# A change to a kernel

A Trainium2 kernel in raw Bass. Each change is traced through the code before it is run; then its result is given, and at the end why.

## The inputs

The reference program's inputs, by name, type and shape:

~~~text
x: float32 [16, 256, 512]
ctx_2048: float32 [16, 256, 512]
L0_attn_qkv_w: float32 [3072, 512]
L0_attn_qkv_b: float32 [3072]
L0_attn_out_w: float32 [512, 2048]
L0_attn_out_b: float32 [512]
L0_attn_sinks: float32 [32]
L0_xattn_ssm_kernel: float32 [32, 512]
L0_xattn_D: float32 [32]
L0_ffn_factors: float32 [8, 512, 512]
L0_ffn_bias: float32 [512]
~~~

## The kernel

This version passes the check below. Parts that the changes do not touch are left out, as marked.

~~~python
import math
from contextlib import ExitStack
import numpy as np
import concourse.bass as bass
from concourse import mybir
F32 = mybir.dt.float32
I32 = mybir.dt.int32
F32R = mybir.dt.float32r
ALU = mybir.AluOpType
ACT = mybir.ActivationFunctionType
AX = mybir.AxisListType
P = 128
B, T, D = 16, 256, 512
NT = T // P
KD = D // P
HD = 64
NKV, QM = 8, 4
NH = NKV * QM
GS = NKV // 2
GW = (QM + 2) * HD
RW = (QM + 1) * HD
SM_SCALE = 1.0 / math.sqrt(HD)
MASKED = 1.0e30
CHUNK = 2 * (QM + 2) * HD
EPS = 1e-5
SK = P + T
CH, CD = 32, 8
RANK = 8
NPAIR = CD * (CD + 1) // 2
BG = 8
NBG = B // BG
NY = BG * NPAIR
PADW = P + D
def rope_tables():
    theta, scaling, alpha, beta, icl = 150000.0, 32.0, 1.0, 32.0, 256
    half = HD // 2
    freq = theta ** (np.arange(0, HD, 2, dtype=np.float32) / HD)
    conc = 0.1 * math.log(scaling) + 1.0
    low = half * math.log(icl / (beta * 2 * math.pi)) / math.log(theta)
    high = half * math.log(icl / (alpha * 2 * math.pi)) / math.log(theta)
    ramp = np.clip((np.arange(half, dtype=np.float32) - low) / (high - low), 0.0, 1.0)
    mask = 1.0 - ramp
    inv = 1.0 / (scaling * freq) * (1.0 - mask) + 1.0 / freq * mask
    ang = np.outer(np.arange(T, dtype=np.float32), inv)
    cos = (np.cos(ang) * conc).astype(np.float32)
    sin = (np.sin(ang) * conc).astype(np.float32)
    key = np.stack([np.concatenate([cos, cos], axis=1), np.concatenate([-sin, sin], axis=1)], axis=1)
    tab = np.stack([-SM_SCALE * key] * QM + [key], axis=2).astype(np.float32)
    return np.ascontiguousarray(tab.reshape(NT, P, 2 * (QM + 1) * HD).transpose(1, 0, 2))
def score_masks():
    q, k = np.arange(P)[:, None], np.arange(P)[None, :]
    later = np.where(k > q, MASKED, 0.0)
    return np.concatenate([later, np.zeros((P, P)), q > k, q <= k], axis=1).astype(np.float32)
def wait_apart(eng, passed, *waits):
    for s, v in waits:
        if not isinstance(v, int) or v > 0:
            eng.wait_ge(s, v)
    eng.sem_inc(passed, 1)
def attention_part(nc, x, wqkv, bqkv, wout, bout, sinks, rope, masks, ident, factors, ssm_pad, dcoef,
# ... lines 60 to 65 stand in the diff
            return ctx.enter_context(nc.sbuf_tensor(name, shape, dt))
        def ps(name):
            return ctx.enter_context(nc.psum_tensor(name, [P, 512], F32))
        def sem(name):
            return ctx.enter_context(nc.semaphore(name))
        wh = sb("wh", [P, GS, KD, GW], F32R)
        wl = sb("wl", [P, GS, KD, GW], F32R)
        woh = sb("woh", [P, GS, 2, D], F32R)
        wol = sb("wol", [P, GS, 2, D], F32R)
        bias_sb = sb("bias_sb", [P, GS, GW])
        bo_sb = sb("bo_sb", [P, D])
        sink_sb = sb("sink_sb", [P, NH])
        rope_sb = sb("rope_sb", [P, NT, 2, QM + 1, HD])
        mask_sb = sb("mask_sb", [P, 4 * P])
        id_sb = sb("id_sb", [P, P])
        x_in = sb("x_in", [P, NT, D])
        xn = sb("xn", [P, NT, D])
        xTh = sb("xTh", [P, 2, NT, KD, P], F32R)
        xTl = sb("xTl", [P, 2, NT, KD, P], F32R)
        stats = sb("stats", [P, NT, 6])
        mv = sb("mv", [P, NT, 2])
        veps = sb("veps", [P, NT])
        rstd = sb("rstd", [P, NT])
        mhalf = sb("mhalf", [P, NT])
        qk = sb("qk", [P, 2, QM + 1, HD])
        m1 = sb("m1", [P, 2, QM + 1, HD])
        m2 = sb("m2", [P, 2, QM + 1, HD])
        qr = sb("qr", [P, 2, QM + 2, HD])
        vv = sb("vv", [P, NKV, NT, HD])
        qT = sb("qT", [P, 2, 3, T])
        pr = sb("pr", [P, 4, 2, T])
        mx = sb("mx", [P, 4, 2 * NT])
        sk = sb("sk", [P, 4, 2 * NT])
        es = sb("es", [P, 4, 2 * NT])
        ac = sb("ac", [P, 4, 2 * NT])
        pT = sb("pT", [P, 2, 2, SK])
        den = sb("den", [P, 4, 2 * NT])
        rden = sb("rden", [P, 4, 2 * NT])
        oTh = sb("oTh", [P, 4, NT, 2, P], F32R)
        oTl = sb("oTl", [P, 4, NT, 2, P], F32R)
        xb = sb("xb", [P, NT, D])
        x1 = sb("x1", [P, NT, D])
        work = sb("work", [P, 3 * CHUNK])
        x1n = work[:, 0:NT * D].rearrange("p (t d) -> p t d", t=NT)
        x1T = work[:, NT * D:2 * NT * D].rearrange("p (c t) -> p c t", c=KD)
        st2 = sb("st2", [P, NT, 6])
        mv2 = sb("mv2", [P, NT, 2])
        ve2 = sb("ve2", [P, NT])
        rs2 = sb("rs2", [P, NT])
        tap0 = sb("tap0", [CH, 2])
        wP = ps("wP")
        tP = ps("tP")
        sP = ctx.enter_context(nc.psum_tensor("sP", [P, 2, 512], F32))
        pP = ps("pP")
        vP = ps("vP")
        oP = [ps("oP0"), ps("oP1")]
        c_in = sem("c_in")
        id_in = sem("id_in")
        mask_landed = sem("mask_landed")
        passed = sem("passed")
        raw_in = [sem(f"raw_in{i}") for i in range(3)]
        hi_done = sem("hi_done")
        lo_done = sem("lo_done")
        spill = sem("spill")
        w_in = [sem(f"w_in{g}") for g in range(GS)]
        wo_in = [sem(f"wo_in{g}") for g in range(GS)]
        tap_in = sem("tap_in")
        tap_added = sem("tap_added")
        tap_out = sem("tap_out")
        f_in = sem("f_in")
        x_landed = sem("x_landed")
        xb_landed = sem("xb_landed")
        mhalf_set = sem("mhalf_set")
        ln_chain = sem("ln_chain")
        ve_ready = sem("ve_ready")
        rstd_ready = sem("rstd_ready")
        xn_ready = sem("xn_ready")
# ... lines 143 to 148 stand in the diff
        m_ready = sem("m_ready")
        qr_ready = sem("qr_ready")
        qt_done = sem("qt_done")
        qt_evac = sem("qt_evac")
        s_done = sem("s_done")
        masked = sem("masked")
        sk_ready = sem("sk_ready")
        es_ready = sem("es_ready")
        pt_done = sem("pt_done")
        pt_evac = sem("pt_evac")
        pt_masked = sem("pt_masked")
        merged = sem("merged")
        pv_done = sem("pv_done")
        den_ready = sem("den_ready")
        rden_ready = sem("rden_ready")
        pn_ready = sem("pn_ready")
        ot_hi = sem("ot_hi")
        ot_lo = sem("ot_lo")
        out_done = sem("out_done")
        xb_ready = sem("xb_ready")
        x1_ready = sem("x1_ready")
        ln2_chain = sem("ln2_chain")
        ve2_ready = sem("ve2_ready")
        rs2_ready = sem("rs2_ready")
        x1n_ready = sem("x1n_ready")
        x1t_done = sem("x1t_done")
        x1t_evac = sem("x1t_evac")
        x1_stored = sem("x1_stored")
        x1t_stored = sem("x1t_stored")
        block = ctx.enter_context(nc.Block())
        NCONST = 4
        NM, HM = 2 * B // 2, B // 2
        def chunks(gs):
            return [("qkv", g, i) for g in gs for i in range(2)] + [("out", g, i) for g in gs for i in range(2)]
        first_chunks, second_chunks = chunks(range(GS)), chunks(range(GS, NKV))
        NF = len(first_chunks)
        def raw_of(c):
            kind, g, i = c
            if kind == "qkv":
                return wqkv[:, i * 2:i * 2 + 2, g, :], 2 * GW
            return wout[:, 2 * g + i, :], D
        def placed(c, w, wo):
            kind, g, i = c
            if kind == "qkv":
                return w[:, g % GS, i * 2:i * 2 + 2, :].rearrange("p c n -> p (c n)")
            return wo[:, g % GS, i, :]
        FIRST_PEELED = 4
        def first_of(k):
            return range(min(FIRST_PEELED + 2 * k, NF), min(FIRST_PEELED + 2 * k + 2, NF))
        def second_step(n):
            return divmod((NF - FIRST_PEELED) // 2 + n, 16)
        def second_of(number, k):
            return [n for n in range(len(second_chunks)) if second_step(n) == (number, k)]
        def wait(eng, s, value):
            if isinstance(value, int) and value <= 0:
                return
            eng.wait_ge(s, value)
        class Body:
            def __init__(self, m, sweep, number=None):
                self.m, self.sweep, self.number = m, sweep, number
                self.first = number == 0
                self.drain = number == NM
                self.joint = number == HM
            def here(self, p, lag):
                n = p - lag
                return not (self.first and n < 0) and not (self.drain and n >= 0)
            def old_sweep(self):
                return 0 if self.joint else self.sweep
        def bodies(eng, body):
            body(Body(0, 0, 0))
            body(Body(1, 0, 1))
            with eng.Fori(2, HM - 1) as m:
                body(Body(m, 0))
            body(Body(HM - 1, 0, HM - 1))
            body(Body(HM, 1, HM))
            body(Body(HM + 1, 1, HM + 1))
            with eng.Fori(HM + 2, NM - 1) as m:
# ... lines 226 to 233 stand in the diff
        def _(sp):
            sp.dma_start(x_in[:], rows(x, 0)).then_inc(x_landed, 16)
            sp.dma_start(id_sb[:], ident).then_inc(id_in, 16)
            def load_raw(n, c):
                src, width = raw_of(c)
                dst = work[:, (n % 3) * CHUNK:(n % 3) * CHUNK + width]
                if c[0] == "qkv":
                    dst = dst.rearrange("p (c n) -> p c n", c=2)
                sp.dma_start(dst, src).then_inc(raw_in[n % 3], 16)
            for n, c in enumerate(first_chunks):
                if n == 2:
                    sp.dma_start(bias_sb[:].rearrange("p g n -> p (g n)"), bqkv[0:GS * GW].partition_broadcast(P)).then_inc(c_in, 16)
                    sp.dma_start(rope_sb[:].rearrange("p t a m d -> p t (a m d)"), rope).then_inc(c_in, 16)
                if n == 4:
                    sp.dma_start(mask_sb[:], masks).then_inc(mask_landed, 16)
                    sp.dma_start(sink_sb[:], sinks.partition_broadcast(P)).then_inc(c_in, 16)
                    sp.dma_start(bo_sb[:], bout.partition_broadcast(P)).then_inc(c_in, 16)
                if n == 6:
                    sp.wait_ge(xn_ready, 2)
                    sp.dma_start(x_in[:], rows(x, 1)).then_inc(x_landed, 16)
                if n >= 3:
                    sp.wait_ge(lo_done, n - 2)
                load_raw(n, c)
            sp.dma_start(tap0[:, 0:1], ssm_pad[:, P - 1:P], allow_slow_non_contiguous=True).then_inc(tap_in, 16)
# ... lines 258 to 263 stand in the diff
            def split_stores(n):
                kind, g, i = second_chunks[n]
                width = raw_of(second_chunks[n])[1]
                dst = (wq_dram if kind == "qkv" else wo_dram)[g - GS]
                sp.wait_ge(hi_done, NF + n + 1)
                sp.wait_ge(lo_done, NF + n + 1)
                for part in range(2):
                    sp.dma_start(dst[part][:, i * width:(i + 1) * width],
                                 work[:, (part + 1) * CHUNK:(part + 1) * CHUNK + width]).then_inc(spill, 16)
# ... lines 273 to 280 stand in the diff
                        split_stores(n)
# ... lines 282 to 299 stand in the diff
                    if not (y.drain and a == 1):
                        nb = b + 1
                        late = y.old_sweep() == 1
                        if y.joint and a == 1:
                            nb, late = 0, True
# ... lines 305 to 310 stand in the diff
            bodies(sp, body)
            sp.wait_ge(x1_stored, 16 * 2 * B)
            sp.wait_ge(x1t_stored, 16 * B)
            sp.wait_ge(tap_out, 16)
        @block.tensor
        def _(pe):
            pe.wait_ge(id_in, 16)
            def tp_free(y, p, j, slot):
                w = 2 * y.m + p // 4
                r = p % 4
# ... lines 321 to 330 stand in the diff
                        wait(pe, x1t_evac, x1_uses)
                elif slot == "last":
                    pe.wait_ge(qt_evac, q_uses)
                elif slot == "first":
# ... lines 335 to 341 stand in the diff
                else:
                    pe.wait_ge(qt_evac, q_uses)
            def x_transposes(v, j):
                pe.wait_ge(xn_ready, 2 * v + j + 1)
                for c in range(KD):
                    last = pe.transpose(tP[:, c * P:(c + 1) * P], xn[:, j, c * P:(c + 1) * P], id_sb[:])
                last.then_inc(xt_done, 1)
            def qkv(y, p, j):
                h = 16 * y.m + 2 * p + j
# ... lines 351 to 357 stand in the diff
                    pe.wait_ge(w_in[p], 48)
                wait(pe, qk_ready, h)
                wait(pe, v_ready, h)
                steps = [(xTh, wh), (xTl, wh), (xTh, wl)]
                for c in range(KD):
                    for n, (a, w) in enumerate(steps):
                        last = pe.matmul(wP[:, 0:GW], a[:, p // 4, j, c, :], w[:, g, c, :],
                                         start=(c == 0 and n == 0), stop=(c == KD - 1 and n == 2))
                last.then_inc(qkv_done, 1)
            def q_transposes(y, p, j):
                h = 16 * y.m + 2 * (p - 1) + j
                pe.wait_ge(qr_ready, h + 1)
                tp_free(y, p, j, "middle")
                for c in range(3):
                    last = pe.transpose(tP[:, c * P:(c + 1) * P],
                                        qr[:, j, 2 * c:2 * c + 2, :].rearrange("p a d -> p (a d)"), id_sb[:])
                last.then_inc(qt_done, 1)
            def scores(y, p, j):
                h = 16 * y.m + 2 * (p - 2) + j
                s = p % 2
                pe.wait_ge(qt_evac, h - j + 2)
                wait(pe, masked, h)
                for t in range(NT):
                    for a in range(2):
                        r = slice(a * HD, a * HD + HD)
                        k0 = t * P
                        last = pe.matmul(sP[:, a, k0:P + 2 * k0], qT[r, s, j, t * P:(t + 1) * P],
                                         qT[r, s, 2, 0:(t + 1) * P], start=True, stop=True)
                last.then_inc(s_done, 1)
            def p_transposes(y, p, j):
                h = 16 * y.m + 2 * (p - 3) + j
                pe.wait_ge(pn_ready, h + 1)
                wait(pe, pt_masked, h)
                for a in range(2):
                    for t in range(NT):
                        last = pe.transpose(pP[:, (2 * a + t) * P:(2 * a + t + 1) * P],
                                            pr[:, (2 * p + 2 + j) % 4, a, t * P:(t + 1) * P], id_sb[:])
                last.then_inc(pt_done, 1)
            def pv(y, u, j):
                h = 16 * y.m + 2 * u + j
                s = j % 2
                vu = vv[:, u % NKV]
                pe.wait_ge(pt_masked, h + 1)
                pe.wait_ge(v_ready, h - j + 2)
                wait(pe, ot_lo, h)
                for k in range(NT):
                    for a in range(2):
                        last = pe.matmul(vP[a * HD:(a + 1) * HD, k * P:T], vu[:, k, :],
                                         pT[:, s, a, 2 * k * P:2 * P + k * P], start=(k == 0), stop=(k == 1))
                last.then_inc(pv_done, 1)
            def out_projection(y, p, j):
# ... lines 409 to 411 left out
                if y.first:
                    pe.wait_ge(lo_done, 2 * GS + 2 * (p - 5) + 2)
                if y.number == 1 and p == 0:
                    pe.wait_ge(lo_done, NF)
                if y.joint and p >= 5:
                    pe.wait_ge(wo_in[g], 32)
                if y.number == HM + 1 and p == 0:
# ... lines 419 to 422 left out
                for c in range(2):
                    for n, (a, w) in enumerate(steps):
# ... lines 425 to 427 left out
            def x1_transposes(y, p, j):
                pe.wait_ge(x1n_ready, 4 * y.m - 4 + 2 * (p // 4) - 2 * B + j + 1)
                tp_free(y, p, j, "first" if j else "last")
                for c in range(KD):
                    last = pe.transpose(tP[:, c * P:(c + 1) * P], x1n[:, j, c * P:(c + 1) * P], id_sb[:])
                last.then_inc(x1t_done, 1)
            x_transposes(0, 0)
            pe.wait_ge(xt_lo, 1)
            x_transposes(0, 1)
            def body(y):
                for p in range(8):
                    for j in range(2):
                        if y.here(p, 3):
                            p_transposes(y, p, j)
                        if not y.drain:
                            qkv(y, p, j)
                        if p % 4 == 3 and j == 1 and y.old_sweep():
                            x1_transposes(y, p, j)
                        if y.here(p, 1):
                            q_transposes(y, p, j)
                        if y.here(p, 2):
                            scores(y, p, j)
                        if x_next(y, p, j):
                            tp_free(y, p, j, "last")
                            x_transposes(2 * y.m + p // 4 + 1, p % 4 - 1)
                        if p % 4 == 3 and j == 0 and y.old_sweep():
                            x1_transposes(y, p, j)
                        u, jj = (p - 4, 1) if j == 0 else (p - 3, 0)
                        if y.here(u, 0):
                            pv(y, u, jj)
                        if y.here(p, 5):
                            out_projection(y, p, j)
            bodies(pe, body)
        @block.scalar
        def _(act):
            def split_high(n, src, dst):
                act.copy(dst, src).then_inc(hi_done, 1)
            def second_high(n):
                width = raw_of(second_chunks[n])[1]
                act.wait_ge(raw_in[0], 16 * ((NF + 2) // 3 + n + 1))
                wait(act, spill, 32 * n)
                if n == 0:
                    act.wait_ge(lo_done, NF)
                split_high(n, work[:, 0:width], work[:, CHUNK:CHUNK + width].bitcast(F32R))
            def reload(g):
                act.wait_ge(qkv_done, 16 * (HM - 1) + 2 * (4 + g) + 2)
                act.wait_ge(v_ready, 16 * (HM - 1) + 2 * (4 + g) + 2)
                act.wait_ge(spill, 32 * len(second_chunks))
                act.dma_start(wh[:, g].rearrange("p c n -> p (c n)").bitcast(F32), wq_dram[g, 0]).then_inc(w_in[g], 16)
                act.dma_start(wl[:, g].rearrange("p c n -> p (c n)").bitcast(F32), wq_dram[g, 1]).then_inc(w_in[g], 16)
                act.dma_start(bias_sb[:, g], bqkv[(GS + g) * GW:(GS + g + 1) * GW].partition_broadcast(P)).then_inc(w_in[g], 16)
            def reload_out(g):
# ... lines 480 to 488 stand in the diff
                act.wait_ge(qt_done, h + 1)
                wait(act, s_done, h - j - 2)
                act.copy(qT[:, (p - 1) % 2, :, j * P:(j + 1) * P],
                         tP[:, 0:3 * P].rearrange("p (c t) -> p c t", c=3)).then_inc(qt_evac, 1)
            def exps(y, p, j):
                h = 16 * y.m + 2 * (p - 2) + j
                s = (2 * p + j) % 4
                act.wait_ge(masked, h + 1)
                wait(act, den_ready, h - 3)
                for a in range(2):
                    for t in range(NT):
                        cols = slice(t * P, (t + 1) * P)
                        i = 2 * a + t
                        act.activation(pr[:, s, a, cols], pr[:, s, a, cols], ACT.Exp, bias=mx[:, s, i:i + 1],
                                       scale=-1.0, accum_out=ac[:, s, i:i + 1])
                act.wait_ge(sk_ready, h + 1)
                act.activation(es[:, s, :], sk[:, s, :], ACT.Exp).then_inc(es_ready, 1)
            def p_evac(y, p, j):
                h = 16 * y.m + 2 * (p - 3) + j
                act.wait_ge(pt_done, h + 1)
                wait(act, pv_done, h - 1)
                act.copy(pT[:, j, :, 0:P], pP[:].rearrange("p (a k) -> p a k", a=2)[:, :, 0:P]).then_inc(pt_evac, 1)
            def o_high(y, u, j):
                h = 16 * y.m + 2 * u + j
                act.wait_ge(pv_done, h + 1)
                wait(act, out_done, h - j - 6)
                act.copy(oTh[:, u % 4, :, j, :], vP[:, 0:T].rearrange("p (t n) -> p t n", t=NT)).then_inc(ot_hi, 1)
            def x1_evac(y, p, j):
                n = 4 * y.m - 4 + 2 * (p // 4) - 2 * B + j
                act.wait_ge(x1t_done, n + 1)
                wait(act, x1t_stored, 8 * (n - j))
                act.copy(x1T[:, :, j * P:(j + 1) * P], tP[:, 0:D].rearrange("p (c t) -> p c t", c=KD)).then_inc(x1t_evac, 1)
            def first_high(n):
                width = raw_of(first_chunks[n])[1]
                act.wait_ge(raw_in[n % 3], 16 * (n // 3 + 1))
                split_high(n, work[:, (n % 3) * CHUNK:(n % 3) * CHUNK + width], placed(first_chunks[n], wh, woh))
# ... lines 525 to 531 stand in the diff
                        if y.here(p, 3):
                            p_evac(y, p, j)
                        if p % 4 == 3 and j == 1 and y.old_sweep():
                            x1_evac(y, p, j)
# ... lines 536 to 542 stand in the diff
                        if y.here(u, 0):
                            o_high(y, u, jj)
                        if y.here(p, 2):
                            exps(y, p, j)
                        if y.first:
                            for n in first_of(2 * p + j):
                                first_high(n)
                        for n in second_of(y.number, 2 * p + j):
                            second_high(n)
                    if y.number == HM - 1 and p >= 5:
                        reload(p - 5)
                    if y.joint and p == 0:
                        reload(3)
                    if y.joint and 2 <= p < 6:
                        reload_out(p - 2)
            bodies(act, body)
        @block.gpsimd
        def _(pool):
            pool.memset(mhalf[:], -0.5).then_inc(mhalf_set, 1)
            pool.wait_ge(mhalf_set, 1)
            def power(src, dst, ready, done, n):
                pool.wait_ge(ready, n)
                pool.tensor_tensor(dst[:], src[:], mhalf[:], ALU.pow).then_inc(done, 1)
            def cos_sin_parts(y, p, j):
                h = 16 * y.m + 2 * p + j
                pool.wait_ge(qk_ready, h + 1)
                wait(pool, qr_ready, h - 1)
                pool.tensor_tensor(m1[:, j], qk[:, j], rope_sb[:, j, 0], ALU.mult)
                half = HD // 2
                for s in range(2):
                    d, o = s * half, (1 - s) * half
                    last = pool.tensor_tensor(m2[:, j, :, d:d + half], qk[:, j, :, o:o + half],
                                              rope_sb[:, j, 1, :, d:d + half], ALU.mult)
                last.then_inc(m_ready, 1)
            def sinks_shifted(y, p, j):
                h = 16 * y.m + 2 * (p - 2) + j
                s = (2 * p + j) % 4
                sweep = 0 if y.joint and p < 2 else y.sweep
                head = QM * (GS * sweep + (p - 2) % GS) + 2 * j
                pool.wait_ge(masked, h + 1)
                pool.tensor_tensor(sk[:, s, :].rearrange("p (a t) -> p a t", a=2), mx[:, s, :].rearrange("p (a t) -> p a t", a=2),
                                   sink_sb[:, head:head + 2].unsqueeze(2).broadcast_to([P, 2, NT]), ALU.add).then_inc(sk_ready, 1)
            power(veps, rstd, ve_ready, rstd_ready, 1)
            pool.wait_ge(c_in, 16 * NCONST)
            def body(y):
                for p in range(8):
# ... lines 589 to 595 stand in the diff
                        if y.here(p, 2):
                            sinks_shifted(y, p, j)
                    a = p // 4
                    if p % 4 == 3 and not y.old_sweep() and not (y.first and a == 0) and not (y.joint and a == 1):
                        pool.wait_ge(xb_landed, 16 * (2 * y.m + a))
                        for t in range(NT):
                            last = pool.tensor_tensor(xb[:, t, :], xb[:, t, :], bo_sb[:], ALU.add)
                        last.then_inc(xb_ready, 1)
                    if y.first:
                        if p > 0:
                            pool.wait_ge(f_in, 16 * p)
                            pool.dma_start(fsum[:], factors[p], accum_op=ALU.add, max_dma_last_dim=4 * D).then_inc(f_in, 16)
                        else:
                            pool.dma_start(fsum[:], factors[0]).then_inc(f_in, 16)
                    if y.first and p == 7:
                        pool.wait_ge(tap_in, 48)
                        pool.tensor_tensor(tap0[:, 0:1], tap0[:, 0:1], tap0[:, 1:2], ALU.add).then_inc(tap_added, 1)
            bodies(pool, body)
            pool.wait_ge(f_in, 16 * RANK)
        @block.vector
        def _(dve):
            def layernorm_start(src, st, mvv, ve, chain, n, ready):
                for t in range(NT):
                    last = dve.bn_stats(st[:, t, :], src[:, t, :])
                last.then_inc(chain, 1)
                wait_apart(dve, passed, (chain, n + 1))
                for t in range(NT):
                    last = dve.bn_aggr(mvv[:, t, :], st[:, t, :])
                last.then_inc(chain, 1)
                dve.wait_ge(chain, n + 2)
                dve.tensor_scalar(ve[:], mvv[:, :, 1], EPS, None, ALU.add).then_inc(ready, 1)
            def layernorm_end(dst, src, mvv, rs, done):
                for t in range(NT):
                    dve.tensor_scalar(dst[:, t, :], src[:, t, :], mvv[:, t, 0:1], rs[:, t:t + 1],
                                      ALU.subtract, ALU.mult).then_inc(done, 1)
            def ln1_start(v):
                dve.wait_ge(x_landed, 16 * v + 16)
                layernorm_start(x_in, stats, mv, veps, ln_chain, 2 * v, ve_ready)
            def ln1_end(v):
                dve.wait_ge(rstd_ready, v + 1)
                wait(dve, xt_done, 2 * v)
                layernorm_end(xn, x_in, mv, rstd, xn_ready)
            def x_low(v, s, j):
                dve.wait_ge(xt_hi, 2 * v + j + 1)
                wait(dve, qkv_done, 8 * v - 8)
                dve.tensor_tensor(xTl[:, s, j].rearrange("p c t -> p (c t)"), tP[:, 0:D],
                                  xTh[:, s, j].rearrange("p c t -> p (c t)").bitcast(F32), ALU.subtract).then_inc(xt_lo, 1)
            def o_low(y, u, j):
                h = 16 * y.m + 2 * u + j
                dve.wait_ge(ot_hi, h + 1)
                dve.tensor_tensor(oTl[:, u % 4, :, j, :], vP[:, 0:T].rearrange("p (t n) -> p t n", t=NT),
                                  oTh[:, u % 4, :, j, :].bitcast(F32), ALU.subtract).then_inc(ot_lo, 1)
            def qkv_evac(y, p, j):
                h = 16 * y.m + 2 * p + j
                g = p % GS
                dve.wait_ge(qkv_done, h + 1)
                wait(dve, m_ready, h - 1)
                if y.joint and p < GS:
# ... lines 654 to 702 left out
            def residual(y, a, t):
# ... lines 704 to 706 left out
                    dve.wait_ge(xb_landed, 16 * v + 16)
                else:
                    dve.wait_ge(xb_ready, v + 1)
                dve.wait_ge(out_done, 8 * v + 7 + t)
                wait(dve, x1_stored, 16 * v)
                dve.tensor_tensor(x1[:, t, :], oP[t][:], xb[:, t, :], ALU.add).then_inc(x1_ready, 1)
                if late and t == NT - 1:
                    dve.wait_ge(x1_ready, 2 * v + 2)
                    layernorm_start(x1, st2, mv2, ve2, ln2_chain, 2 * (v - B), ve2_ready)
            def ln2_end(y, a):
                v = 2 * y.m - 2 + a - B
                dve.wait_ge(rs2_ready, v + 1)
                wait(dve, x1t_done, 2 * v)
                layernorm_end(x1n, x1, mv2, rs2, x1n_ready)
            dve.wait_ge(mhalf_set, 1)
            ln1_start(0)
            ln1_end(0)
            def first_low(n):
                c = first_chunks[n]
                width = raw_of(c)[1]
                dve.wait_ge(hi_done, n + 1)
                dve.tensor_tensor(placed(c, wl, wol), work[:, (n % 3) * CHUNK:(n % 3) * CHUNK + width],
                                  placed(c, wh, woh).bitcast(F32), ALU.subtract).then_inc(lo_done, 1)
            for n in range(FIRST_PEELED):
                first_low(n)
                if n < NT:
                    x_low(0, 0, n)
            dve.wait_ge(c_in, 16 * NCONST)
            def second_low(n):
                width = raw_of(second_chunks[n])[1]
                dve.wait_ge(hi_done, NF + n + 1)
                dve.tensor_tensor(work[:, 2 * CHUNK:2 * CHUNK + width].bitcast(F32R), work[:, 0:width],
                                  work[:, CHUNK:CHUNK + width], ALU.subtract).then_inc(lo_done, 1)
            def body(y):
                for p in range(8):
                    for j in range(2):
                        u, jj = (p - 1, 1) if j == 0 else (p, 0)
                        if y.here(u, 0):
                            rotate(y, u, jj)
                        u, jj = (p - 3, 1) if j == 0 else (p - 2, 0)
                        if y.here(u, 0):
                            divide(y, u, jj)
                        if y.here(p, 3):
                            mask_transposed(y, p, j)
                        if not y.drain:
                            qkv_evac(y, p, j)
                        if y.here(p, 2):
                            mask_min(y, p, j)
                        if x_next(y, p, j):
                            x_low(2 * y.m + p // 4 + 1, (p // 4 + 1) % 2, p % 4 - 1)
# ... lines 757 to 763 stand in the diff
                                ln1_end(2 * y.m + p // 4 + 1)
                        if not y.first:
                            if p % 4 == j ^ 1 and p % 4 < 2:
                                residual(y, p // 4, 1 - j)
                            if p % 4 == 1 and j == 1 and y.old_sweep():
                                ln2_end(y, p // 4)
                        if y.first:
                            for n in first_of(2 * p + j):
                                first_low(n)
                        for n in second_of(y.number, 2 * p + j):
                            second_low(n)
            bodies(dve, body)
def conv_part(nc, ctx_in, pad_dram, q2_dram, big):
    with ExitStack() as ctx:
        def sb(name, shape):
            return ctx.enter_context(nc.sbuf_tensor(name, shape, F32))
        def sem(name):
            return ctx.enter_context(nc.semaphore(name))
        kk = sb("kk", [P, 2, KD, 12, BG])
        tap = sb("tap", [P, 2, D])
        kv = sb("kv", [P, 2, KD, NY])
        qs = sb("qs", [P, 2, KD, 12, BG])
        terms = sb("terms", [P, 2, KD, 5 * 8 * BG])
        res = sb("res", [P, 2, KD, CD * BG])
        y = ctx.enter_context(nc.psum_tensor("y", [P, 2, KD, 512], F32))
        conv_passed = sem("conv_passed")
        q_landed = [sem(f"q_landed{g}") for g in range(NBG)]
        kk_landed = [sem(f"kk_landed{i}") for i in range(2)]
        tap_landed = [sem(f"tap_landed{i}") for i in range(2)]
        kv_ready = sem("kv_ready")
        qs_ready = sem("qs_ready")
        conv_done = sem("conv_done")
        terms_ready = sem("terms_ready")
        three_added = sem("three_added")
        two_added = sem("two_added")
        one_added = sem("one_added")
        res_ready = sem("res_ready")
        res_placed = sem("res_placed")
        block = ctx.enter_context(nc.Block())
        def units(eng, body):
            for bg in range(NBG):
                base = bg * CH
                if bg == 0:
                    body(0, 0, bg, 0)
                    body(1, 1, bg, 1)
                with eng.Fori(1 if bg == 0 else 0, CH // 2) as i:
                    for s in range(2):
                        body(base + 2 * i + s, 2 * i + s, bg, s)
        def wait(eng, s, value):
            if isinstance(value, int) and value <= 0:
                return
            eng.wait_ge(s, value)
# ... lines 816 to 843 left out
        def _(act):
# ... lines 845 to 853 left out
            for bg in range(NBG):
                base = bg * CH
                fetch(base, 0, bg, 0)
                if bg == 0:
                    for b in range(BG, B):
# ... lines 859 to 883 left out
        def _(dve):
            n = CD * BG
            def body(u, h, bg, s):
# ... lines 887 to 892 left out
                part = tt.ap[0]
                row = [5 * n, KD]
                def at(first, *dims):
                    return bass.AP(tensor=tt.tensor, offset=tt.offset + first, ap=[list(part), row, *dims])
# ... lines 897 to 919 left out
def mix_part(nc, x1_dram, big, bias, ident, fsum, out):
    NV = B * NT
    with ExitStack() as ctx:
        def sb(name, shape, dt=F32):
            return ctx.enter_context(nc.sbuf_tensor(name, shape, dt))
        def sem(name):
            return ctx.enter_context(nc.semaphore(name))
# ... lines 927 to 971 left out
        def wait(eng, s, value):
            if isinstance(value, int) and value <= 0:
                return
            eng.wait_ge(s, value)
# ... lines 976 to 1000 left out
        def _(act):
# ... lines 1002 to 1015 left out
            rows = out.rearrange("b (t p) d -> (b t) p d", p=P)
            def body(v, w):
# ... lines 1018 to 1022 left out
                if has(v, 4):
                    store(v - 4, t, rows[v - 4])
# ... lines 1025 to 1043 left out
        def _(pe):
            pe.wait_ge(const_in, 16)
            def body(v, w):
# ... lines 1047 to 1059 left out
                if has(v, 3):
# ... lines 1061 to 1064 left out
                    for c in range(KD):
                        for n, (a, f) in enumerate([(nTh, fh), (nTl, fh), (nTh, fl)]):
# ... lines 1067 to 1101 left out
def decoder_layer(nc, x, ctxt, wqkv, bqkv, wout, bout, sinks, ssm_pad, dcoef, factors, bias, rope, masks, ident, out):
    x1_dram = nc.dram_tensor("x1_rows", [B, T, D], F32).ap()
    q2_dram = nc.dram_tensor("q2_cols", [B, P, KD, T], F32).ap()
    pad_dram = nc.dram_tensor("padded_taps", [CH, PADW], F32).ap()
    with nc.sbuf_tensor("fsum", [P, KD, D], F32) as fsum:
        attention_part(nc, x, wqkv, bqkv, wout, bout, sinks, rope, masks, ident, factors, ssm_pad, dcoef,
                       x1_dram, q2_dram, pad_dram, fsum)
        with nc.sbuf_tensor("big", [P, B, KD, T], F32) as big:
# ... lines 1110 to 1137 left out
def kernel(**inputs):
# ... lines 1139 to 1142 left out
    args = {name: nc.dram_tensor(f"in_{name}", a.shape, mybir.dt.from_np(a.dtype), kind="ExternalInput").ap()
            for name, a in arrays.items()}
    out = nc.dram_tensor("out_rows", [B, T, D], F32, kind="ExternalOutput").ap()
# ... lines 1146 to 1148 left out
~~~

## The check

Each version is built for the chip and then run in the instruction-level simulator with its race detector on. The run must end, and the outputs must be finite and agree with the reference within bounds. A version can fail by a data race, a semaphore race, a deadlock, NaN or inf, wrong values, a read of memory that it has not written, or a refusal by the build. The simulator fills memory that was never written with NaN and refuses most reads of bytes that still belong to an earlier tile. The race detector takes semaphore waits and drains, with what follows from them, as order. Queue order serves between TensorE's matmuls and transposes, except in the row-tile case below; on another engine it does not order a compute instruction's write after an earlier compute instruction's read, whatever the distance. It also counts as data races, when nothing orders them, two engines on one PSUM bank and 32-partition quadrant, reads included; two matmuls from different row tiles of one tiling mode into one bank and quadrant; and two Pool instructions in which different Q7 cores both read or both write the same 16 partitions, the cores being counted from each operand's start partition. A wait on an engine's compute instruction covers its earlier compute instructions. Most reads of SBUF or PSUM bytes last written under another tensor's name are refused, padding included.

## Change 1, to the kernel above

~~~diff
--- before.py
+++ after.py
@@ -60,6 +60,7 @@
                    x1_dram, q2_dram, pad_dram, fsum):
     part_dram = nc.dram_tensor("x_part_rows", [B, T, D], F32).ap()
     wq_dram = nc.dram_tensor("w_split", [GS, 2, P, KD * GW], F32).ap()
+    xt_dram = nc.dram_tensor("xt_split", [B, 2, P, NT * KD * P], F32).ap()
     wo_dram = nc.dram_tensor("wo_split", [GS, 2, P, 2 * D], F32).ap()
     with ExitStack() as ctx:
         def sb(name, shape, dt=F32):
@@ -143,6 +144,8 @@
         xt_done = sem("xt_done")
         xt_hi = sem("xt_hi")
         xt_lo = sem("xt_lo")
+        xt_saved = [sem(f"xt_saved{s}") for s in range(2)]
+        xt_loaded = [sem(f"xt_loaded{s}") for s in range(2)]
         qkv_done = sem("qkv_done")
         qk_ready = sem("qk_ready")
         v_ready = sem("v_ready")
@@ -226,8 +229,10 @@
                 body(Body(m, 1))
             body(Body(NM - 1, 1, NM - 1))
             body(Body(NM, 1, NM))
+        def fresh(y, p):
+            return y.sweep == 0 and not (y.number == HM - 1 and p >= 4)
         def x_next(y, p, j):
-            return p % 4 in (1, 2) and j == 0 and not (y.drain or y.number == NM - 1 and p >= 4)
+            return p % 4 in (1, 2) and j == 0 and fresh(y, p)
         def rows(a, b):
             return a[b].rearrange("(t p) d -> p t d", p=P)
         @block.sync
@@ -258,6 +263,15 @@
             sp.dma_start(tap0[:, 1:2], dcoef).then_inc(tap_in, 16)
             sp.dma_start(pad_dram, ssm_pad).then_inc(tap_in, 16)
             sp.dma_start(xb[:], rows(x, 0)).then_inc(xb_landed, 16)
+            def x_save(v, s):
+                sp.wait_ge(xt_lo, 2 * v + 2)
+                for part, t in enumerate((xTh, xTl)):
+                    sp.dma_start(xt_dram[v, part], t[:, s].rearrange("p t c q -> p (t c q)").bitcast(F32)).then_inc(xt_saved[s], 16)
+            def x_reload(y, v, s):
+                sp.wait_ge(qkv_done, 8 * v - 8)
+                sp.wait_ge(xt_saved[s], 32 * HM)
+                for part, t in enumerate((xTh, xTl)):
+                    sp.dma_start(t[:, s].rearrange("p t c q -> p (t c q)").bitcast(F32), xt_dram[v - B, part]).then_inc(xt_loaded[s], 16)
             def split_loads(n):
                 sp.wait_ge(lo_done, NF + n)
                 load_raw(3 * (NF + n), second_chunks[n])
@@ -273,8 +287,10 @@
             def body(y):
                 m = y.m
                 if y.first:
+                    x_save(0, 0)
                     sp.wait_ge(xn_ready, 4)
                     sp.dma_start(x_in[:], rows(x, 2)).then_inc(x_landed, 16)
+                    x_save(1, 1)
                 for n in range(len(second_chunks)):
                     if y.number == second_step(n)[0]:
                         split_loads(n)
@@ -282,18 +298,20 @@
                 if y.first:
                     sp.wait_ge(xn_ready, 6)
                     sp.dma_start(x_in[:], rows(x, 3)).then_inc(x_landed, 16)
+                    x_save(2, 0)
                     return
                 if y.number == 1:
                     sp.wait_ge(tap_added, 1)
                     sp.wait_ge(tap_in, 48)
                     sp.dma_start(pad_dram[:, P - 1:P], tap0[:, 0:1], allow_slow_non_contiguous=True).then_inc(tap_out, 16)
                 for a in range(2):
-                    b = 2 * m + a + 1 - B * y.sweep
-                    if y.number == HM - 1 and a == 1:
-                        b = 0
-                    if not (y.drain or y.number == NM - 1 and a == 1 or y.number == 1 and a == 0):
-                        sp.wait_ge(xn_ready, 4 * m + 2 * a + 2)
-                        sp.dma_start(x_in[:], rows(x, b)).then_inc(x_landed, 16)
+                    b = 2 * m + a + 1
+                    if fresh(y, 4 * a):
+                        if not (y.number == 1 and a == 0):
+                            sp.wait_ge(xn_ready, 4 * m + 2 * a + 2)
+                            sp.dma_start(x_in[:], rows(x, b)).then_inc(x_landed, 16)
+                    elif not (y.drain or y.number == NM - 1 and a == 1):
+                        x_reload(y, b, 1 - a)
                     b = 2 * m - 2 + a - B * y.old_sweep()
                     sp.wait_ge(x1_ready, 4 * m - 2 + 2 * a)
                     sp.dma_start(rows(x1_dram if y.old_sweep() else part_dram, b), x1[:]).then_inc(x1_stored, 16)
@@ -305,6 +323,8 @@
                         if late:
                             sp.wait_ge(x1_stored, 16 * (2 * m - B + a))
                         sp.dma_start(xb[:], rows(part_dram if late else x, nb)).then_inc(xb_landed, 16)
+                    if fresh(y, 4 * a):
+                        x_save(2 * m + a + 1, 1 - a)
                     if y.old_sweep():
                         sp.wait_ge(x1t_evac, 4 * m - 2 + 2 * a - 2 * B)
                         sp.dma_start(q2_dram[b], x1T).then_inc(x1t_stored, 16)
@@ -321,10 +341,10 @@
                 last = slot == "last"
                 q_uses = 16 * NM if y.drain and p > 0 else 16 * y.m + 2 * (p - 1) + j + last
                 x_uses = 2 * (w + 1) + int((r, j) > (1, 0)) + int((r, j) > (2, 0))
-                if y.drain or y.number == NM - 1 and p >= 4:
-                    x_uses = 4 * B
+                if not fresh(y, p):
+                    x_uses = 2 * B
                 x1_uses = 2 * (w - 2 - B) + (0 if r < 3 or j == 0 else 1 if slot == "first" else 2)
-                if y.first or y.drain or y.joint or y.number == NM - 1:
+                if y.first or y.drain or y.joint or y.number in (HM - 1, NM - 1):
                     wait(pe, qt_evac, q_uses)
                     wait(pe, xt_lo, x_uses)
                     if y.old_sweep():
@@ -335,7 +355,7 @@
                     pe.wait_ge(x1t_evac, x1_uses)
                 elif j == 0:
                     pe.wait_ge(qt_evac, q_uses)
-                elif r in (1, 2):
+                elif r in (1, 2) and not y.sweep:
                     pe.wait_ge(xt_lo, x_uses)
                 elif r == 3 and y.old_sweep():
                     pe.wait_ge(x1t_evac, x1_uses)
@@ -351,7 +371,10 @@
                 v = 2 * y.m + p // 4
                 g = p % GS
                 if p % 4 == 0:
-                    pe.wait_ge(xt_lo, 2 * v + j + 1)
+                    if y.sweep:
+                        pe.wait_ge(xt_loaded[p // 4], 32 * (y.m - HM + 1))
+                    else:
+                        pe.wait_ge(xt_lo, 2 * v + j + 1)
                 if y.first and p < GS:
                     pe.wait_ge(lo_done, 2 * p + 2)
                 if y.joint and p < GS:
@@ -480,9 +503,10 @@
                 act.wait_ge(out_done, 16 * (HM - 1) + 2 * (4 + g) + 2)
                 act.dma_start(woh[:, g].rearrange("p c n -> p (c n)").bitcast(F32), wo_dram[g, 0]).then_inc(wo_in[g], 16)
                 act.dma_start(wol[:, g].rearrange("p c n -> p (c n)").bitcast(F32), wo_dram[g, 1]).then_inc(wo_in[g], 16)
-            def x_high(v, s, j):
+            def x_high(v, s, j, saves):
                 act.wait_ge(xt_done, 2 * v + j + 1)
                 wait(act, qkv_done, 8 * v - 8)
+                wait(act, xt_saved[s], 32 * saves)
                 act.copy(xTh[:, s, j], tP[:, 0:D].rearrange("p (c t) -> p c t", c=KD)).then_inc(xt_hi, 1)
             def q_evac(y, p, j):
                 h = 16 * y.m + 2 * (p - 1) + j
@@ -525,7 +549,7 @@
             for n in range(FIRST_PEELED):
                 first_high(n)
                 if n < NT:
-                    x_high(0, 0, n)
+                    x_high(0, 0, n, 0)
             def body(y):
                 for p in range(8):
                     for j in range(2):
@@ -536,7 +560,7 @@
                         if y.here(p, 1):
                             q_evac(y, p, j)
                         if x_next(y, p, j):
-                            x_high(2 * y.m + p // 4 + 1, (p // 4 + 1) % 2, p % 4 - 1)
+                            x_high(2 * y.m + p // 4 + 1, (p // 4 + 1) % 2, p % 4 - 1, y.m + p // 4)
                         if p % 4 == 3 and j == 0 and y.old_sweep():
                             x1_evac(y, p, j)
                         u, jj = (p - 4, 1) if j == 0 else (p - 3, 0)
@@ -589,7 +613,7 @@
                     for j in range(2):
                         if not y.drain:
                             cos_sin_parts(y, p, j)
-                        if p % 4 == 0 and j == 0 and not (y.drain or y.number == NM - 1 and p == 4):
+                        if p % 4 == 0 and j == 0 and fresh(y, p):
                             power(veps, rstd, ve_ready, rstd_ready, 2 * y.m + p // 4 + 2)
                         if p % 4 == 1 and j == 0 and y.old_sweep():
                             power(ve2, rs2, ve2_ready, rs2_ready, 2 * y.m - 1 + p // 4 - B)
@@ -757,7 +781,7 @@
                         u, jj = (p - 4, 1) if j == 0 else (p - 3, 0)
                         if y.here(u, 0):
                             o_low(y, u, jj)
-                        if p % 4 == 0 and not (y.drain or y.number == NM - 1 and p == 4):
+                        if p % 4 == 0 and fresh(y, p):
                             if j == 0:
                                 ln1_start(2 * y.m + p // 4 + 1)
                             else:
~~~

### Trace

1. Hunks in order.
- New DRAM tensor `xt_dram` [16, 2, 128, 1024].
- Four new semaphores, `xt_saved[2]` and `xt_loaded[2]`.
- `fresh(y, p)`; `x_next` now uses it.
- SP gains `x_save` (slot s of `xTh`/`xTl` to DRAM) and `x_reload` (back again).
- SP first body saves v=0, 1, 2.
- SP later bodies load `x_in` only when fresh, else reload; a save follows the `xb` load.
- `tp_free` (bank `tP`): `x_uses = 2 * B` when not fresh, body HM-1 joins the full-wait group, and the `r in (1, 2)` branch is limited to sweep 0.
- `qkv` waits on `xt_loaded` in sweep 1.
- `x_high` gains an `xt_saved` wait.
- Pool `power` and DVE `ln1_start`/`ln1_end` use `fresh`.

2. Constants: NM=16, HM=8, NF=16. Body m handles v=2m (p 0-3, slot 0) and v=2m+1 (p 4-7, slot 1). Sweep 0 is v=0..15, sweep 1 is v=16..31. `fresh` is false for all of sweep 1 and for body 7 with p>=4, where the next v would be 16. So layer norm 1, transposes, highs and lows run for v=0..15 only. PE, ACT and DVE gate on the one `x_next`; Pool's `power` and DVE's `ln1_start` on the one `fresh`, so producers and consumers pair up.

3. Is every v saved once, in the right slot? The first body calls `x_save(0, 0)`, `x_save(1, 1)`, `x_save(2, 0)`. Body m calls `x_save(2 * m + a + 1, 1 - a)`: m=1 gives (3,1) and (4,0); m=6 gives (13,1) and (14,0); m=7 with a=0 gives (15,1), and a=1 is not fresh. Each slot gets 8 saves of 32, which is 256 = `32 * HM`.

4. Are saved bytes complete and protected? `x_save` waits `xt_lo >= 2v+2`. DVE's low waited `xt_hi`, so ACT's `xTh` writes come before too. The next writer of slot s is `x_high` with `saves = y.m + p // 4`. For v=2m+1, slot 1 earlier holds 1,3,..,2m-1, m saves. For v=2m+2, slot 0 holds 0,2,..,2m, m+1 saves. Both match. DVE's `xTl` write waits on `xt_hi`, which follows ACT's wait, so it is covered as well.

5. Could two saves on one semaphore satisfy a wait early? The Trainium skill's DMA page warns that DMAs in flight sharing a semaphore can fill each other's count. Here a wait for 32k asks for the full total of all saves issued so far on that slot, and save k+1 needs `xt_lo` of a v whose `x_high` already passed that wait. No later increments can be in flight. The 256 wait is the final total.

6. Reloads: `b = 2m+a+1`, slot `1 - a`. m=7, a=1 gives v=16 slot 0; m=8 gives 17 slot 1 and 18 slot 0; m=14, a=1 gives 30 slot 0; m=15, a=0 gives 31 slot 1; a=1 there and the drain are skipped. Eight per slot. The guard `qkv_done >= 8v-8` is 120 for v=16, all matmuls of v=14, the slot's last user. For v=17 it is 128, all of v=15. The 256 wait orders the overwrite after the save's reads, and the DRAM read after the DRAM write. `v - B` runs 0..15, inside `xt_dram`.

7. PE's `xt_loaded[p // 4] >= 32 * (y.m - HM + 1)`: m=8 needs 32 in each slot (v=16, 17); m=10 at p=0 needs 96 (16, 18, 20); m=15 needs 256. The next reload of a slot needs `qkv_done` after this wait, so the counts are exact. Slot 1 is read only at p>=4, under its own wait.

8. Can SP's added blocking close a cycle? In the first body the prelude's last raw load needs `lo_done` 13, reached at step k=4. `x_save(1, 1)` needs `xt_lo` 4, from v=1's lows at p=1 and p=2, and those need `x_in` for v=1, already issued at n=6. `split_loads(0)` follows and feeds k=6. `x_save(2, 0)` needs lows at p=5, 6, whose `x_in` load preceded it and whose `x_high` wants only v=0's save, also earlier.

9. Middle body m: SP at a=0 waits `x1_ready` 4m-2 (p=1), loads `xb`, then waits the low of v=2m+1 (p=2). That load precedes Pool's `xb` use at p=3. Then `x_in` for 2m+2 is issued, needed at p=4. At a=1 it waits `x1_ready` (p=5), loads `xb`, then the low at p=6; next comes `x_in` for 2m+3, needed in the next body. ACT's save waits always name saves from an earlier SP body. No cycle.

10. Sweep 1: body 7, a=1 waits `qkv_done` 120 (p=3), before `x1_ready` at p=5. Body 9 finishes `x1t_evac` 2 at p=3, then waits `qkv_done` 152, the qkv just before in PE order, and feeds body 10. Body 9's reload of v=19 waits 144, the end of body 8, and PE uses it at body 9 p=4. Nothing up to there waits on a later SP line. Body 15, a=0 waits 240 and feeds p=4.

11. `tP` reuse. Body 7, p=2, j=0, "last": w=14, `x_uses` = 30+1 = 31, the lows before that transpose. At p=2, j=1 it is 32, and stays 32 = `2 * B`, the new total, so joint, NM-1 and drain waits can be met. In ordinary sweep-1 bodies at r=1 or 2, j=1, the prior user is the query transpose of j=0, and the branch falls to `pe.wait_ge(qt_evac, q_uses)`, exactly h. At r=3, j=0 the "last" slot adds one; j=1 "first" waits `x1t_evac`; the middle after it does too. DVE no longer touches the bank there, so no collision arises.

12. Did removed layer-norm waits protect anything else in sweep 1? `x1` is read by `ln2_end` and rewritten by the next `residual`. That `residual` waits `out_done`, whose projection follows PE's `x1n_ready` wait at p%4==3 provided its step is later: the count 8v+7 for the next v falls four p steps on. `mv2` rides the same chain. Lines 654 to 702 are left out; the printed lines show no other use of the removed chain.

13. Legality: SP copies 128 rows of 4096 contiguous bytes SBUF to DRAM and back, F32R viewed as F32 on both sides, so no cast, which the DMA page reserves for GpSimd. No SBUF growth; four semaphores against the skill's 256. x has not changed between sweeps, so reloaded bytes equal what recomputation gave.

14. The riskiest new access is the reload writing a slot PE and a save have read; `sp.wait_ge(qkv_done, 8 * v - 8)` with `sp.wait_ge(xt_saved[s], 32 * HM)` closes it. No fault was found; residual doubt lies in unseen DVE lines. The forecast is a pass.

Verdict before the run: it passes the check (chance of passing: 90 in 100).

### Result

The version passed the check. It also gave the right result on a Trainium2 chip.

## Why change 1 passed

A near version failed with a semaphore race:

~~~text
SemaphoreRace: PE (I-3479) waits for semaphore $133 xt_loaded >= 32, which can be met by SP (I-315) (incremented it to 16), SP (I-316) (incremented it to 32) and also by SP (I-322) (incremented it to 48), SP (I-323) (incremented it to 64): on hardware the wait may pass after either.
~~~

From that version to this one (the hunks that bear on the fault; 3 others are left out):

~~~diff
--- before.py
+++ after.py
@@ -145,6 +145,6 @@
         xt_hi = sem("xt_hi")
         xt_lo = sem("xt_lo")
-        xt_saved = sem("xt_saved")
-        xt_loaded = sem("xt_loaded")
+        xt_saved = [sem(f"xt_saved{s}") for s in range(2)]
+        xt_loaded = [sem(f"xt_loaded{s}") for s in range(2)]
         qkv_done = sem("qkv_done")
         qk_ready = sem("qk_ready")
@@ -267,10 +267,10 @@
                 sp.wait_ge(xt_lo, 2 * v + 2)
                 for part, t in enumerate((xTh, xTl)):
-                    sp.dma_start(xt_dram[v, part], t[:, s].rearrange("p t c q -> p (t c q)").bitcast(F32)).then_inc(xt_saved, 16)
+                    sp.dma_start(xt_dram[v, part], t[:, s].rearrange("p t c q -> p (t c q)").bitcast(F32)).then_inc(xt_saved[s], 16)
             def x_reload(y, v, s):
                 sp.wait_ge(qkv_done, 8 * v - 8)
-                sp.wait_ge(xt_saved, 32 * (B if y.sweep else B - 1))
+                sp.wait_ge(xt_saved[s], 32 * HM)
                 for part, t in enumerate((xTh, xTl)):
-                    sp.dma_start(t[:, s].rearrange("p t c q -> p (t c q)").bitcast(F32), xt_dram[v - B, part]).then_inc(xt_loaded, 16)
+                    sp.dma_start(t[:, s].rearrange("p t c q -> p (t c q)").bitcast(F32), xt_dram[v - B, part]).then_inc(xt_loaded[s], 16)
             def split_loads(n):
                 sp.wait_ge(lo_done, NF + n)
@@ -373,5 +373,5 @@
                 if p % 4 == 0:
                     if y.sweep:
-                        pe.wait_ge(xt_loaded, 32 * (v - B + 1))
+                        pe.wait_ge(xt_loaded[p // 4], 32 * (y.m - HM + 1))
                     else:
                         pe.wait_ge(xt_lo, 2 * v + j + 1)
~~~

The riskiest place is the pair of reloads for the two slots, which can be in flight together. Reload v=17 waits for `qkv_done` 128, the end of body 7, and for the saves. Nothing in those waits orders it after PE's body-8 wait for v=16, or after the increments of v=16's reload.

In the near version both reloads raised one `xt_loaded`, and PE waited for `32 * (v - B + 1)`, so 32 for v=16. The message shows that 32 can be met by I-315 and I-316, or with I-322 and I-323. Those are likely the reloads of v=16 and v=17. The rule comes from the message, and the DMA page of the Trainium skill agrees: two DMAs in flight on one semaphore can fill each other's count, so where both slots' reloads can be in flight at a wait that counts only one of them, each slot needs its own.

Here `pe.wait_ge(xt_loaded[p // 4], 32 * (y.m - HM + 1))` counts one slot. The next reload of slot 0, v=18, waits for `qkv_done` 136. That is the last matmul step of v=16, and PE reaches it only after its wait for 32. At each wait the awaited value is therefore everything issued on that semaphore. `xt_saved[s]` keeps the same discipline for the saves. The chip run was right as well; the near version on a chip was not run.

The trace in hindsight. Step 7 decided the case: 32 in each slot for m=8, 96 at m=10, 256 at m=15, with the next reload of a slot held behind `qkv_done`. Step 5 did the same for the saves and named the danger that the near version met on `xt_loaded`. Step 12 rested partly on lines 654 to 702, left out; the pass settles that doubt for the check, and the chip run gave the right values. The cycle question of steps 8 to 10 is settled too, since the run ended.

To carry over. When a change adds DMA reloads into two alternating buffers, check for each semaphore whether the next increment is held behind the wait for the previous total, or behind the increments which that wait counts; if reloads of both buffers can be in flight at a wait that counts only one of them, give each buffer its own semaphore.
